# A change to a kernel

A Trainium2 kernel in raw Bass. Each change is traced through the code before it is run; then its result is given, and at the end why.

## The inputs

From the reference program:

~~~python
kernel_name = 'mk_dlrm_tower_d1_rec_r8_80fd6e'
~~~

The reference program's inputs, by name, type and shape:

~~~text
dense_ctx: float32 [2048, 16]
ids: int32 [2048, 27]
tbl_0: float32 [12500, 128]
tbl_1: float32 [1250, 128]
tbl_2: float32 [12500, 128]
tbl_3: float32 [12500, 128]
tbl_4: float32 [1250, 128]
tbl_5: float32 [1000, 128]
tbl_6: float32 [1000, 128]
tbl_7: float32 [125000, 128]
tbl_8: float32 [1000, 128]
tbl_9: float32 [1000, 128]
tbl_10: float32 [1000, 128]
tbl_11: float32 [1000, 128]
tbl_12: float32 [1000, 128]
tbl_13: float32 [1250, 128]
tbl_14: float32 [1000, 128]
tbl_15: float32 [1000, 128]
tbl_16: float32 [12500, 128]
tbl_17: float32 [1000, 128]
tbl_18: float32 [1250, 128]
tbl_19: float32 [1000, 128]
tbl_20: float32 [1250, 128]
tbl_21: float32 [1000, 128]
tbl_22: float32 [12500, 128]
tbl_23: float32 [12500, 128]
tbl_24: float32 [1000, 128]
tbl_25: float32 [12500, 128]
tbl_26: float32 [1000, 128]
W_top1: float32 [3823, 512]
b_top1: float32 [512]
W_top2: float32 [512, 256]
b_top2: float32 [256]
W_top3: float32 [256, 1]
~~~

## The kernel

This version passes the check below. Parts that the changes do not touch are left out, as marked.

~~~python
from contextlib import ExitStack
import concourse.bass as bass
from concourse import mybir
F32 = mybir.dt.float32
F32R = mybir.dt.float32r
I32 = mybir.dt.int32
ACT = mybir.ActivationFunctionType
ALU = mybir.AluOpType
P = 128
def pair_layout(features):
    deltas = (features - 1) // 2
    per_chunk = features // 3
    first_pair = features * P
    first_ctx = first_pair + features * (features - 1) // 2
    rows = []
    for c in range(3):
        for i in range(c * per_chunk, (c + 1) * per_chunk):
            for delta in range(1, deltas + 1):
                a, b = sorted((i, (i + delta) % features))
                rows.append(first_pair + a * features - a * (a + 1) // 2 + b - a - 1)
            rows.append(first_ctx + i)
    return rows
def dlrm_tower(nc, ids, ids_rows, fetch_ids, table_row, tables, ctx_rows, w_dense, w_pairs, b1_t, w2, b2, w3, eye, out):
    B, NF = ids.shape
    D = tables[0].shape[1]
    HID1 = w_dense.shape[1]
    HID2 = w2.shape[1]
    TILES = B // P
    CTX = ctx_rows.shape[1]
    assert D == P and B % P == 0 and TILES % 2 == 0 and TILES >= 6 and NF == 27
    assert HID1 == 512 and HID2 <= 512 and HID1 % P == 0
    DELTAS = (NF - 1) // 2
    ROWS_I = NF // 3
    assert CTX == NF
    ROW = DELTAS + 1
    K_PAIR = ROWS_I * ROW
    CHUNKS = NF + 3
    C1 = HID1 // P
    FEATS = 3
    GROUPS = NF // FEATS
    RING = 6
    SPLIT = 3
    SLOT = 32
    ROWS_Q = P // 4
    HALVES = 2
    ROUNDS = 4
    BLOCKS = ROWS_Q // ROUNDS
    WRAP = DELTAS
    WIDE = NF + WRAP - 1
    STAGES = 5
    SEQUENCE = [0, 1, 2, 3, 4, 5, 6, "pairs", 7, 8]
    LAST_SEQUENCE = [0, 1, 2, 3, 4, "pairs", 5, 6, 7, 8]
    LAST = TILES - 1
    ORDER = [(t, n) for t in range(TILES) for n in (LAST_SEQUENCE if t == LAST else SEQUENCE) if t or n != "pairs"]
    PICKED = NF - 1
    TABLE_AFTER = 15
    PICK_ROWS = tables[PICKED].shape[0] // PICK_CHUNKS
    assert PICK_ROWS * PICK_CHUNKS == tables[PICKED].shape[0] and PICK_ROWS <= P
    picked_t = ids_rows.rearrange("(t b) -> t b", b=2 * P)
    FETCHED = NF - 2
    FETCH_TILES = [4, 6, 9, 11, 14]
    FETCH_ROWS = tables[FETCHED].shape[0]
    LOADED = 32
    def picks_start(t):
        return t % 2 == 0
    def gathered_feats(t, g):
        if g < GROUPS - 1:
            return range(FEATS)
        return [k for k in range(FEATS) if g * FEATS + k != PICKED
                and not (g * FEATS + k == FETCHED and t in FETCH_TILES)]
# ... lines 71 to 73 left out
    with ExitStack() as ctx:
        def sb(name, shape, dt=F32):
            return ctx.enter_context(nc.sbuf_tensor(name, shape, dt))
        def pb(name, shape):
            return ctx.enter_context(nc.psum_tensor(name, shape, F32))
        def sem(name):
            return ctx.enter_context(nc.semaphore(name))
# ... lines 81 to 87 left out
        identity = sb("identity", [P, P])
        with nc.sbuf_tensor("w_stage", [P, STAGES, HID1], F32) as w_stage:
            pass
        with ExitStack() as late:
            def later(name, shape, dt):
                return late.enter_context(nc.sbuf_tensor(name, shape, dt))
# ... lines 94 to 96 left out
        with nc.sbuf_tensor("y_rows", [TILES, P], F32) as y_rows:
# ... lines 98 to 102 left out
        next_high = sb("next_high", [P, P], F32R)
        next_low = sb("next_low", [P, P], F32R)
        table_row_sb = sb("table_row_sb", [PICK_ROWS, PICK_CHUNKS], I32)
        idx = sb("idx", [P, TILES, NF], I32)
        fetch_ids_sb = sb("fetch_ids_sb", [TILES, P], I32)
        gathered = sb("gathered", [P, RING, FEATS, D])
        emb = [sb(f"emb_{k}", [P, P, SLOT]) for k in range(2)]
        emb_high = sb("emb_high", [P, SPLIT, FEATS, P], F32R)
        emb_low = sb("emb_low", [P, SPLIT, FEATS, P], F32R)
        emb_high_f32 = emb_high[:].bitcast(F32)
        ctx_sb = sb("ctx_sb", [P, 2, CTX])
        with ExitStack() as early:
            pick_first = early.enter_context(nc.sbuf_tensor("pick_first", [PICK_ROWS, PICK_CHUNKS, 2 * P], F32R))
            pick_ids_first = early.enter_context(nc.sbuf_tensor("pick_ids_first", [PICK_ROWS, 2 * P], I32))
        prod = sb("prod", [P, NF, ROWS_Q])
        products = sb("products", [P, WIDE, ROWS_Q])
        pairs = sb("pairs", [P, NF, ROW])
# ... lines 120 to 128 left out
        p_hid1 = [pb(f"p_hid1_{k}", [P, HID1]) for k in range(2)]
        p_group = [pb(f"p_group_{k}", [P, 4, P]) for k in range(2)]
        p_prod = pb("p_prod", [P, 2, 512])
        p_hid1_t = pb("p_hid1_t", [P, C1, P])
# ... lines 133 to 141 left out
        next_copied = sem("next_copied")
# ... lines 143 to 150 left out
        round_done = sem("round_done")
        pairs_transposed = sem("pairs_transposed")
        hid1_done = sem("hid1_done")
        hid1_transposed = sem("hid1_transposed")
        hid2_done = sem("hid2_done")
        w_high_done = sem("w_high_done")
        group_high_done = sem("group_high_done")
        group_copied = sem("group_copied")
        first_copied = sem("first_copied")
        inter_high_done = sem("inter_high_done")
        hid1_relu_done = sem("hid1_relu_done")
        hid1_high_done = sem("hid1_high_done")
        zeroed = sem("zeroed")
        w_low_done = sem("w_low_done")
        group_low_done = sem("group_low_done")
        second_copied = sem("second_copied")
        rows_done = sem("rows_done")
        ctx_used = sem("ctx_used")
        pairs_placed = sem("pairs_placed")
        inter_low_done = sem("inter_low_done")
        hid1_copied = sem("hid1_copied")
        hid1_low_done = sem("hid1_low_done")
# ... lines 173 to 176 left out
        last_placed = sem("last_placed")
        def wait(eng, s, value):
            if not isinstance(value, int) or value > 0:
                eng.wait_ge(s, value)
        W1_CHUNKS = [("w1", c, P if c < NF else K_PAIR) for c in range(CHUNKS)]
        W2_PAIRS = [("w2", c, P) for c in range(0, C1, 2)]
        TABLE_HALVES = [("table", h, PICK_ROWS) for h in range(2)]
        STAGED = W1_CHUNKS[:TABLE_AFTER] + TABLE_HALVES + W1_CHUNKS[TABLE_AFTER:] + W2_PAIRS
        EARLY = NF + len(TABLE_HALVES)
        pair_base = [c * K_PAIR for c in range(3)]
        def staged_upto(f):
            return f + len(TABLE_HALVES) * (f > TABLE_AFTER)
        CONSTS = 4
        def ring_slot(t, g):
            return (t * GROUPS + g) % RING
        def bank_of(t, n):
            return p_group[ORDER.index((t, n)) % 2][:, 0:FEATS, :]
        def next_bank_of(t):
            return p_group[ORDER.index((t, GROUPS - 1)) % 2][:, FEATS, :]
        def feats_in(t, g):
            return FEATS if g < GROUPS - 1 or picks_start(t) else FEATS - 1
        def occupant_before(t, n):
            return ORDER[ORDER.index((t, n)) - 2]
        last_prod_bank = [p_prod[:, 0, :], p_prod[:, 1, :], p_hid1[(LAST - 1) % 2][:],
                          p_hid1_t[:].rearrange("p c b -> p (c b)")]
        last_pairs_bank = [p_group[ORDER.index((LAST, GROUPS - 2)) % 2][:, 0, :], p_prod[:, 0, 0:P], p_prod[:, 1, 0:P]]
        last_hid1_t = [p_hid1_t, p_group[ORDER.index((LAST, GROUPS - 1)) % 2]]
        y_bank = p_group[ORDER.index((LAST, GROUPS - 2)) % 2][:, 0, :]
        def chunk_columns(c):
            return pairs[:, c * ROWS_I:(c + 1) * ROWS_I, :].rearrange("p i n -> p (i n)")
        def diagonals(first, rows):
            return bass.AP(products, first * (ROWS_Q + 1),
                           [[WIDE * ROWS_Q, P], [ROWS_Q + 1, rows], [ROWS_Q, DELTAS]])
        def round_products(t, r):
            bank = last_prod_bank[r] if t == LAST else p_prod[:, r % 2, :]
            return bank[:, 0:BLOCKS * 2 * NF].rearrange("p (k u c) -> p u c k", u=2, c=NF)
        def round_columns(r):
            return prod[:, :, r * BLOCKS:(r + 1) * BLOCKS]
        block = ctx.enter_context(nc.Block())
        @block.sync
        def _(sp):
            def load_weight(n):
                kind, c, rows = STAGED[n]
                wait(sp, w_low_done, n - STAGES + 1)
                slot = n % STAGES
                if kind == "w1" and c < NF:
# ... lines 223 to 234 left out
            def fetch_rows(n, b):
                t = FETCH_TILES[n]
                if b == 0 and n >= 2:
                    sp.wait_ge(group_transposed, FETCH_TILES[n - 2] * GROUPS + GROUPS)
                _, rows = nc.values_load_multi_w_load_instructions(
                    fetch_ids_sb[t:t + 1, b:b + LOADED], engines=[mybir.EngineType.SP], min_val=0, max_val=FETCH_ROWS - 1,
                    skip_runtime_bounds_check_because="ids are row numbers of the table")
                for k in range(LOADED):
                    sp.dma_start(fetched[b + k:b + k + 1, n % 2, :], tables[FETCHED][bass.ds(rows[k], 1), :]).then_inc(
                        rows_fetched[n % 2], 16)
            sp.dma_start(idx[:, 0:1, :], ids_t[:, 0:1, :]).then_inc(ids_loaded[0], 16)
            sp.dma_start(identity[:], eye).then_inc(identity_loaded, 16)
            for n in range(STAGES):
                load_weight(n)
# ... lines 249 to 282 left out
        def _(act):
            def weight_high(n):
                kind, c, rows = STAGED[n]
                slot = n % STAGES
                act.wait_ge(w_loaded[slot], (n // STAGES + 1) * 16)
                if kind == "w1":
                    dst, src = w1_high[0:rows, c, :], w_stage[0:rows, slot, :]
# ... lines 290 to 292 left out
                else:
                    dst = table_high[:].rearrange("p c d -> p (c d)")[:, c * HID1:(c + 1) * HID1]
                    src = w_stage[0:rows, slot, :]
                nc.scalar.activation(dst, src, ACT.Copy).then_inc(w_high_done, 1)
            def load_ctx(t):
                act.wait_ge(ctx_used, t - 1)
                act.dma_start(ctx_sb[:, t % 2, :], ctx_t[:, t, :]).then_inc(ctx_loaded[t % 2], 16)
            def load_pick_ids(t):
                act.wait_ge(w_low_done, len(STAGED))
                act.wait_ge(pick_done, t)
                act.dma_start(pick_ids[:], picked_t[t // 2].partition_broadcast(PICK_ROWS)).then_inc(pick_ids_loaded, 16)
            def copy_high(t, g):
                s = t * GROUPS + g
                n = feats_in(t, g)
                wait(act, group_used, s - SPLIT + 1)
                nc.scalar.activation(emb_high[:, s % SPLIT, 0:n, :], bank_of(t, g)[:, 0:n, :],
                                     ACT.Copy).then_inc(group_high_done, 1)
            def copy_next(t):
                wait(act, group_used, t * GROUPS)
                nc.scalar.activation(next_high[:], next_bank_of(t), ACT.Copy).then_inc(next_high_done, 1)
                wait(act, round_done, t * ROUNDS)
                nc.scalar.activation(emb[(t + 1) % 2][:, :, PICKED], next_bank_of(t), ACT.Copy).then_inc(next_copied, 1)
            def copy_whole(t, g):
                if g == 0:
                    wait(act, round_done, (t - 1) * ROUNDS)
                f0 = g * FEATS
                n = feats_in(t, g)
                nc.scalar.activation(emb[t % 2][:, :, f0:f0 + n].rearrange("p b f -> p f b"),
                                     bank_of(t, g)[:, 0:n, :], ACT.Copy).then_inc(group_copied, 1)
            def group_copies(t, g):
                if t == 0:
                    for n in range(staged_upto(FEATS * g), staged_upto(FEATS * (g + 1))):
                        weight_high(n)
                act.wait_ge(group_transposed, t * GROUPS + g + 1)
                if t == LAST and g == GROUPS - 1:
                    copy_whole(t, g)
                    copy_high(t, g)
                else:
                    copy_high(t, g)
                    copy_whole(t, g)
                if g == GROUPS - 1 and picks_start(t):
                    copy_next(t)
            def copy_first(t, r):
                act.wait_ge(round_done, t * ROUNDS + r + 1)
                wait(act, rows_done, 2 * t)
                nc.scalar.activation(round_columns(r), round_products(t, r)[:, 0], ACT.Copy).then_inc(first_copied, 1)
            def pairs_high(t):
                act.wait_ge(pairs_transposed, t + 1)
                wait(act, hid1_done, t)
                nc.scalar.activation(inter_high[:], bank_of(t + 1, "pairs"), ACT.Copy).then_inc(inter_high_done, 1)
            def last_place_ctx(t):
                act.wait_ge(pairs_transposed, t)
                act.wait_ge(ctx_loaded[t % 2], (t // 2 + 1) * 16)
                nc.scalar.activation(pairs[:, :, DELTAS], ctx_sb[:, t % 2, :], ACT.Copy).then_inc(last_placed, 1)
            def last_place_pairs(t):
                for c in range(3):
                    act.wait_ge(rows_done, 2 * t + min(c, 1) + 1)
                    nc.scalar.activation(pairs[:, c * ROWS_I:(c + 1) * ROWS_I, 0:DELTAS], diagonals(c * ROWS_I, ROWS_I),
                                         ACT.Copy).then_inc(last_placed, 1)
            def last_pairs_high(t):
                act.wait_ge(hid1_done, t)
                for c in range(3):
                    act.wait_ge(pairs_transposed, t + 1 + c)
                    nc.scalar.activation(inter_high[0:K_PAIR, c, :], last_pairs_bank[c][0:K_PAIR, :],
                                         ACT.Copy).then_inc(inter_high_done, 1)
            def relu1(t):
                act.wait_ge(hid1_transposed, t + 1)
                for c in range(C1):
                    nc.scalar.activation(hid1_t[:, c, :], p_hid1_t[:, c, :], ACT.Relu,
                                         bias=b1_sb[:, c:c + 1]).then_inc(hid1_relu_done, 1)
                act.wait_ge(hid1_relu_done, (t + 1) * C1)
                wait(act, hid2_done, t)
                nc.scalar.activation(hid1_high[:], hid1_t, ACT.Copy).then_inc(hid1_high_done, 1)
            def last_relu1(t):
                for c in range(C1):
                    half = c // (C1 // 2)
                    act.wait_ge(hid1_transposed, t + 1 + half)
                    nc.scalar.activation(hid1_t[:, c, :], last_hid1_t[half][:, c, :], ACT.Relu,
                                         bias=b1_sb[:, c:c + 1]).then_inc(hid1_relu_done, 1)
            group_copies(0, 0)
            group_copies(0, 1)
            for k, (t, n) in enumerate(ORDER):
                if n in (0, 1, 2, 3) and 1 <= t < LAST:
                    copy_first(t - 1, n)
                if t == LAST and n in (0, 1, 2):
                    for r in {0: (0, 1), 1: (2,), 2: (3,)}[n]:
                        copy_first(t - 1, r)
                if k + 2 < len(ORDER):
                    ahead_t, ahead = ORDER[k + 2]
                    if (ahead_t, ahead) == (LAST, GROUPS - 2):
                        relu1(LAST - 1)
                    if (ahead_t, ahead) == (LAST, GROUPS - 1):
                        last_place_ctx(LAST)
# ... lines 386 to 389 left out
                if n == 0 and t == 0:
                    act.wait_ge(consts_loaded, CONSTS * 16)
                if n == 0 and t >= 2:
                    relu1(t - 2)
                if t == 1 and n != "pairs" and EARLY + n < len(STAGED):
                    weight_high(EARLY + n)
                if n == 6 and 2 <= t + 1 < TILES:
                    load_ctx(t + 1)
                if n == 7 and t < LAST and picks_start(t + 1):
                    load_pick_ids(t + 1)
            for r in range(ROUNDS):
                copy_first(LAST, r)
            last_place_pairs(LAST)
            last_pairs_high(LAST)
            last_relu1(LAST)
        @block.vector
        def _(dve):
            def weight_low(n):
# ... lines 408 to 417 left out
                else:
                    dst = table_low[:].rearrange("p c d -> p (c d)")[:, c * HID1:(c + 1) * HID1]
                    src = w_stage[0:rows, slot, :]
                    high = table_high[:].bitcast(F32).rearrange("p c d -> p (c d)")[:, c * HID1:(c + 1) * HID1]
                nc.vector.tensor_tensor(dst, src, high, ALU.subtract).then_inc(w_low_done, 1)
            def group_low(t, g):
                s = t * GROUPS + g
                if t == 0:
                    for n in range(staged_upto(FEATS * g), staged_upto(FEATS * (g + 1))):
                        weight_low(n)
                dve.wait_ge(group_high_done, s + 1)
                dve.wait_ge(group_copied, s + 1)
                if g == GROUPS - 1 and picks_start(t):
                    dve.wait_ge(next_high_done, t // 2 + 1)
                    dve.wait_ge(next_copied, t // 2 + 1)
                    nc.vector.tensor_tensor(next_low[:], next_bank_of(t), next_high[:].bitcast(F32),
                                            ALU.subtract).then_inc(next_low_done, 1)
                n = feats_in(t, g)
                nc.vector.tensor_tensor(emb_low[:, s % SPLIT, 0:n, :], bank_of(t, g)[:, 0:n, :],
                                        emb_high_f32[:, s % SPLIT, 0:n, :], ALU.subtract).then_inc(group_low_done, 1)
            def copy_second(t, r):
                dve.wait_ge(first_copied, t * ROUNDS + r + 1)
                for h in range(HALVES):
                    rows = slice((2 * h + 1) * SLOT, (2 * h + 2) * SLOT)
                    nc.vector.tensor_copy(round_columns(r)[rows], round_products(t, r)[rows, 1]).then_inc(second_copied, 1)
            def products_to_rows(t):
                dve.wait_ge(second_copied, (t + 1) * ROUNDS * HALVES)
                wait(dve, pairs_placed, t)
                nc.vector.transpose(products[:, 0:NF - 1, :], prod[:, 1:NF, :]).then_inc(rows_done, 1)
                nc.vector.transpose(products[:, NF - 1:WIDE, :], prod[:, 0:WRAP, :]).then_inc(rows_done, 1)
                dve.wait_ge(rows_done, 2 * (t + 1))
                wait(dve, pairs_transposed, t)
                nc.vector.tensor_copy(pairs[:, :, 0:DELTAS], diagonals(0, NF)).then_inc(pairs_placed, 1)
                dve.wait_ge(ctx_loaded[t % 2], (t // 2 + 1) * 16)
                nc.vector.tensor_copy(pairs[:, :, DELTAS], ctx_sb[:, t % 2, :]).then_inc(ctx_used, 1)
            def last_products_to_rows(t):
                dve.wait_ge(second_copied, (t + 1) * ROUNDS * HALVES)
                dve.wait_ge(pairs_placed, t)
                nc.vector.transpose(products[:, 0:NF - 1, :], prod[:, 1:NF, :]).then_inc(rows_done, 1)
                nc.vector.transpose(products[:, NF - 1:WIDE, :], prod[:, 0:WRAP, :]).then_inc(rows_done, 1)
            def pairs_low(t):
                dve.wait_ge(inter_high_done, t + 1)
                nc.vector.tensor_tensor(inter_low[:], bank_of(t + 1, "pairs"), inter_high_f32,
                                        ALU.subtract).then_inc(inter_low_done, 1)
            def last_pairs_low(t):
                for c in range(3):
                    k = K_PAIR
                    dve.wait_ge(inter_high_done, t + 1 + c)
                    nc.vector.tensor_tensor(inter_low[0:k, c, :], last_pairs_bank[c][0:k, :],
                                            inter_high_f32[0:k, c, :], ALU.subtract).then_inc(inter_low_done, 1)
            def copy_hid1(t):
                dve.wait_ge(hid1_done, t + 1)
                wait(dve, hid1_low_done, t)
                nc.vector.tensor_copy(hid1[:], p_hid1[t % 2][:]).then_inc(hid1_copied, 1)
            def hid1_to_low(t):
                dve.wait_ge(hid1_high_done, t + 1)
                nc.vector.tensor_tensor(hid1_low[:], hid1_t, hid1_high_f32, ALU.subtract).then_inc(hid1_low_done, 1)
            def last_copy_hid1(t):
                dve.wait_ge(hid1_done, t + 1)
                dve.wait_ge(hid1_low_done, t)
                half = HID1 // 2
                for h in range(2):
                    nc.vector.tensor_copy(hid1[:, h * half:(h + 1) * half],
                                          p_hid1[t % 2][:, h * half:(h + 1) * half]).then_inc(hid1_copied, 1)
            def last_hid1_split(t):
                dve.wait_ge(hid2_done, t)
                for c in range(C1):
                    dve.wait_ge(hid1_relu_done, t * C1 + c + 1)
                    nc.vector.tensor_copy(hid1_high[:, c, :], hid1_t[:, c, :]).then_inc(hid1_high_done, 1)
                    dve.wait_ge(hid1_high_done, t + 1 + c)
                    nc.vector.tensor_tensor(hid1_low[:, c, :], hid1_t[:, c, :], hid1_high_f32[:, c, :],
                                            ALU.subtract).then_inc(hid1_low_done, 1)
            def make_pick(t, half):
                if half == 0:
                    dve.wait_ge(pick_ids_loaded, (t // 2 + 1) * 16)
                    wait(dve, pick_used, t // 2)
                onehot, numbers = (pick, pick_ids) if t else (pick_first, pick_ids_first)
                columns = slice(half * P, (half + 1) * P)
                rows = table_row_sb[:].unsqueeze(2).broadcast_to([PICK_ROWS, PICK_CHUNKS, P])
                ids_b = numbers[:, columns].unsqueeze(1).broadcast_to([PICK_ROWS, PICK_CHUNKS, P])
                nc.vector.tensor_tensor(onehot[:, :, columns], ids_b, rows, ALU.is_equal).then_inc(pick_done, 1)
            def layer3(t):
                dve.wait_ge(w_low_done, len(STAGED))
                dve.wait_ge(hid2_done, t + 1)
                wait(dve, y_ready, t)
                nc.vector.tensor_tensor(hid2[:], p_hid2[:, 0:HID2], b2_rows[:], ALU.add).then_inc(bias2_done, 1)
                dve.wait_ge(bias2_done, t + 1)
                nc.vector.scalar_tensor_tensor(out=hid2[:], in0=hid2[:], scalar=0.0, in1=w3_rows[:],
                                               op0=ALU.max, op1=ALU.mult,
                                               accum_out=y[:, t:t + 1]).then_inc(y_ready, 1)
            for e in emb:
                nc.vector.memset(e[:, :, NF:SLOT], 0.0).then_inc(zeroed, 1)
            dve.wait_ge(zeroed, 2)
            group_low(0, 0)
            group_low(0, 1)
            for k, (t, n) in enumerate(ORDER):
                if n in (0, 1, 2, 3) and 1 <= t < LAST:
                    copy_second(t - 1, n)
                if n == 3 and 1 <= t < LAST:
                    products_to_rows(t - 1)
                if t == LAST and n in (0, 1, 2):
                    for r in {0: (0, 1), 1: (2,), 2: (3,)}[n]:
                        copy_second(t - 1, r)
                    if n == 2:
                        products_to_rows(t - 1)
                if k + 2 < len(ORDER):
                    ahead_t, ahead = ORDER[k + 2]
                    if (ahead_t, ahead) == (LAST, GROUPS - 3):
                        copy_hid1(LAST - 1)
# ... lines 527 to 539 left out
                    layer3(t - 2)
                if n in (4, 5) and picks_start(t):
                    make_pick(t, n - 4)
                if n == "pairs" and t < LAST:
                    copy_hid1(t - 1)
            for r in range(ROUNDS):
                copy_second(LAST, r)
            last_products_to_rows(LAST)
            layer3(LAST - 1)
            last_pairs_low(LAST)
            last_copy_hid1(LAST)
            last_hid1_split(LAST)
            layer3(LAST)
            dve.wait_ge(y_transposed, 1)
            nc.vector.tensor_copy(y_rows[:], y_bank[0:TILES, :]).then_inc(y_copied, 1)
        @block.tensor
        def _(pe):
            def wait_for_bank(t, n):
                if ORDER.index((t, n)) < 2:
                    return
                before_t, before = occupant_before(t, n)
                if before == "pairs":
                    pe.wait_ge(inter_low_done, before_t)
                else:
                    pe.wait_ge(group_low_done, before_t * GROUPS + before + 1)
            def landings(t, g):
                groups = range((t * GROUPS + g) % RING, t * GROUPS + g + 1, RING)
                return sum(len(gathered_feats(n // GROUPS, n % GROUPS)) for n in groups)
            def pick_rows(t, dst):
                pe.wait_ge(pick_done, t + 2)
                pe.wait_ge(w_low_done, TABLE_AFTER + len(TABLE_HALVES))
                onehot = pick if t else pick_first
                for c in range(PICK_CHUNKS):
                    nc.tensor.matmul(dst, table_high[:, c, :], onehot[:, c, :], start=c == 0, stop=False)
                    last = nc.tensor.matmul(dst, table_low[:, c, :], onehot[:, c, :], start=False,
                                            stop=c == PICK_CHUNKS - 1)
                last.then_inc(pick_used, 1)
            def transpose_group(t, g):
                slot = ring_slot(t, g)
                wait_for_bank(t, g)
                if g == GROUPS - 1 and picks_start(t):
                    pick_rows(t, p_group[ORDER.index((t, g)) % 2][:, FEATS - 1:FEATS + 1, :])
                pe.wait_ge(group_gathered[slot], landings(t, g) * 16)
                for k in gathered_feats(t, g):
                    last = nc.tensor.transpose(bank_of(t, g)[:, k, :], gathered[:, slot, k, :], identity[:])
                if g == GROUPS - 1 and t in FETCH_TILES:
                    n = FETCH_TILES.index(t)
                    pe.wait_ge(rows_fetched[n % 2], (n // 2 + 1) * P * 16)
                    last = nc.tensor.transpose(bank_of(t, g)[:, FETCHED % FEATS, :], fetched[:, n % 2, :], identity[:])
                last.then_inc(group_transposed, 1)
            def by_sample(columns):
                return columns.rearrange("p (h k u) -> p h u k", h=HALVES, u=2)
            def transpose_pairs(t):
                pe.wait_ge(pairs_placed, t + 1)
                pe.wait_ge(ctx_used, t + 1)
                wait_for_bank(t + 1, "pairs")
                for c in range(3):
                    last = nc.tensor.transpose(by_sample(bank_of(t + 1, "pairs")[0:K_PAIR, c, :]), chunk_columns(c),
                                               identity[:])
                last.then_inc(pairs_transposed, 1)
            def last_transpose_pairs(t, chunks):
                for c in chunks:
                    pe.wait_ge(last_placed, 2 + c)
                    if c == 0:
                        pe.wait_ge(group_low_done, t * GROUPS + GROUPS - 1)
                    nc.tensor.transpose(by_sample(last_pairs_bank[c][0:K_PAIR, :]), chunk_columns(c),
                                        identity[:]).then_inc(pairs_transposed, 1)
            def three_passes(dst, high, low, w_high, w_low, start, stop):
                nc.tensor.matmul(dst, high, w_high, start=start, stop=False)
                nc.tensor.matmul(dst, high, w_low, start=False, stop=False)
                return nc.tensor.matmul(dst, low, w_high, start=False, stop=stop)
            def layer1_group(t, g, feats=range(FEATS)):
                s = t * GROUPS + g
                if g == 0:
                    wait(pe, hid1_copied, t - 1)
                pe.wait_ge(group_low_done, s + 1)
                if g == GROUPS - 1 and not picks_start(t):
                    pe.wait_ge(next_low_done, t // 2 + 1)
                for k in feats:
                    f = g * FEATS + k
                    if t == 0:
                        pe.wait_ge(w_low_done, staged_upto(f + 1))
                    if k < feats_in(t, g):
                        high, low = emb_high[:, s % SPLIT, k, :], emb_low[:, s % SPLIT, k, :]
# ... lines 624 to 626 left out
                if feats[-1] == FEATS - 1:
                    last.then_inc(group_used, 1)
            def layer1_pairs(t, by_chunk=False):
                for c in range(3):
                    if by_chunk or c == 0:
                        pe.wait_ge(inter_low_done, t + 1 + c)
                    k = K_PAIR
                    last = three_passes(p_hid1[t % 2][:], inter_high[0:k, c, :], inter_low[0:k, c, :],
                                        w1_high[0:k, NF + c, :], w1_low[0:k, NF + c, :], False,
                                        c == 2)
                last.then_inc(hid1_done, 1)
            def transpose_hid1(t):
                pe.wait_ge(hid1_copied, t + 1)
                wait(pe, hid1_relu_done, t * C1)
                for c in range(C1):
                    last = nc.tensor.transpose(p_hid1_t[:, c, :], hid1[:, c * P:(c + 1) * P], identity[:])
                last.then_inc(hid1_transposed, 1)
            def last_transpose_hid1(t):
                for half in range(2):
                    pe.wait_ge(hid1_copied, t + 1 + half)
                    for c in range(half * C1 // 2, (half + 1) * C1 // 2):
                        last = nc.tensor.transpose(last_hid1_t[half][:, c, :], hid1[:, c * P:(c + 1) * P],
                                                   identity[:])
                    last.then_inc(hid1_transposed, 1)
            def layer2(t, by_chunk=False):
                wait(pe, bias2_done, t)
                for c in range(C1):
                    if by_chunk or c == 0:
                        pe.wait_ge(hid1_low_done, t + 1 + c)
                    last = three_passes(p_hid2[:, 0:HID2], hid1_high[:, c, :], hid1_low[:, c, :],
                                        w2_high[:, c, :], w2_low[:, c, :], c == 0, c == C1 - 1)
                last.then_inc(hid2_done, 1)
            def pair_products(t, r):
                if r == 0:
                    pe.wait_ge(group_copied, (t + 1) * GROUPS)
                if t == LAST and r == 2:
                    pe.wait_ge(hid1_copied, LAST)
                elif t == LAST and r == 3:
                    pe.wait_ge(hid1_relu_done, LAST * C1)
                else:
                    wait(pe, second_copied, (t * ROUNDS + r - 1) * HALVES)
                bank = last_prod_bank[r] if t == LAST else p_prod[:, r % 2, :]
                for j in range(BLOCKS):
                    for h in range(HALVES):
                        b = h * 2 * ROWS_Q + 2 * (r * BLOCKS + j)
                        x = emb[t % 2][:, b:b + 2, :]
                        last = nc.tensor.matmul(
                            bank[h * 2 * SLOT:(h + 1) * 2 * SLOT, j * 2 * NF:(j + 1) * 2 * NF],
                            x.rearrange("p b f -> p (b f)"), x[:, :, 0:NF], start=True, stop=True)
                last.then_inc(round_done, 1)
            def tile(t):
                for n in SEQUENCE:
                    if (t, n) not in ORDER:
                        continue
                    ahead_t, ahead = ORDER[ORDER.index((t, n)) + 2]
                    if ahead == "pairs":
                        transpose_pairs(ahead_t - 1)
                    else:
                        transpose_group(ahead_t, ahead)
                    if n == "pairs":
                        if t == 1:
                            pe.wait_ge(w_low_done, len(STAGED))
                        layer1_pairs(t - 1)
                    else:
                        layer1_group(t, n)
                    if n in (0, 1, 2) and t >= 1:
                        pair_products(t - 1, n + 1)
                    if n == 3 and t >= 2:
                        layer2(t - 2)
                    if n == GROUPS - 1:
                        pair_products(t, 0)
                        if t >= 1:
                            transpose_hid1(t - 1)
            def last_tile(t):
# ... lines 701 to 731 left out
                layer2(t, by_chunk=True)
                pe.wait_ge(y_ready, TILES)
                nc.tensor.transpose(y_bank[0:TILES, :], y[:], identity[:]).then_inc(y_transposed, 1)
            pe.wait_ge(identity_loaded, 16)
            pe.wait_ge(zeroed, 2)
            transpose_group(0, 0)
            transpose_group(0, 1)
# ... lines 739 to 741 left out
N_TABLES = 27
PICK_CHUNKS = 8
def kernel(**inputs):
    import numpy as np
    import concourse.bacc as bacc
    from concourse.bass_utils import run_bass_kernel_spmd
    nc = bacc.Bacc("TRN2", target_bir_lowering=False, num_devices=1, dynamic_dma_scratch_size=2048)
    w1 = np.asarray(inputs["W_top1"])
    dense_ctx = np.asarray(inputs["dense_ctx"])
    pair_rows = pair_layout(N_TABLES)
    padding = N_TABLES - dense_ctx.shape[1]
    ctx_rows = np.pad(dense_ctx, ((0, 0), (0, padding))).reshape(-1, 2, P // 4, 2, N_TABLES)
    w_padded = np.concatenate([w1, np.zeros((padding, w1.shape[1]), w1.dtype)])
    arrays = {
        "ids": np.asarray(inputs["ids"]),
        "ids_rows": np.ascontiguousarray(np.asarray(inputs["ids"]).T[N_TABLES - 1]),
        "fetch_ids": np.ascontiguousarray(np.asarray(inputs["ids"]).T[N_TABLES - 2]),
        "table_row": np.arange(inputs[f"tbl_{N_TABLES - 1}"].shape[0], dtype=np.int32).reshape(PICK_CHUNKS, -1).T,
        "ctx_rows": np.ascontiguousarray(ctx_rows.transpose(0, 1, 3, 2, 4).reshape(-1, N_TABLES)),
        "w_dense": np.ascontiguousarray(w1[:N_TABLES * P]),
        "w_pairs": np.ascontiguousarray(w_padded[np.array(pair_rows)]),
        "b1_t": np.ascontiguousarray(np.asarray(inputs["b_top1"]).reshape(-1, P).T),
        "w2": np.asarray(inputs["W_top2"]),
        "b2": np.asarray(inputs["b_top2"]),
        "w3": np.asarray(inputs["W_top3"]).reshape(-1),
# ... lines 767 to 771 left out
    aps = {k[:-5]: nc.dram_tensor(k, v.shape, mybir.dt.from_np(v.dtype), kind="ExternalInput").ap()
           for k, v in arrays.items()}
    out = nc.dram_tensor("out_dram", (dense_ctx.shape[0], 1), F32, kind="ExternalOutput").ap()
# ... lines 775 to 779 left out
~~~

## The check

Each version is built for the chip and then run in the instruction-level simulator with its race detector on. The run must end, and the outputs must be finite and agree with the reference within bounds. A version can fail by a data race, a semaphore race, a deadlock, NaN or inf, wrong values, a read of memory that it has not written, or a refusal by the build. The simulator fills memory that was never written with NaN and refuses most reads of bytes that still belong to an earlier tile.

## Change 1, to the kernel above

~~~diff
--- before.py
+++ after.py
@@ -38,11 +38,11 @@
     C1 = HID1 // P
     FEATS = 3
     GROUPS = NF // FEATS
-    RING = 6
+    RING = 8
     SPLIT = 3
     SLOT = 32
     ROWS_Q = P // 4
-    HALVES = 2
+    QUARTERS = 4
     ROUNDS = 4
     BLOCKS = ROWS_Q // ROUNDS
     WRAP = DELTAS
@@ -106,7 +106,8 @@
         idx = sb("idx", [P, TILES, NF], I32)
         fetch_ids_sb = sb("fetch_ids_sb", [TILES, P], I32)
         gathered = sb("gathered", [P, RING, FEATS, D])
-        emb = [sb(f"emb_{k}", [P, P, SLOT]) for k in range(2)]
+        emb = [sb(f"emb_{k}", [P, P * NF + SLOT - NF]) for k in range(2)]
+        emb_rows = [e[:, 0:P * NF].rearrange("p (b f) -> p b f", f=NF) for e in emb]
         emb_high = sb("emb_high", [P, SPLIT, FEATS, P], F32R)
         emb_low = sb("emb_low", [P, SPLIT, FEATS, P], F32R)
         emb_high_f32 = emb_high[:].bitcast(F32)
@@ -156,14 +157,13 @@
         w_high_done = sem("w_high_done")
         group_high_done = sem("group_high_done")
         group_copied = sem("group_copied")
-        first_copied = sem("first_copied")
         inter_high_done = sem("inter_high_done")
         hid1_relu_done = sem("hid1_relu_done")
         hid1_high_done = sem("hid1_high_done")
         zeroed = sem("zeroed")
         w_low_done = sem("w_low_done")
         group_low_done = sem("group_low_done")
-        second_copied = sem("second_copied")
+        round_copied = sem("round_copied")
         rows_done = sem("rows_done")
         ctx_used = sem("ctx_used")
         pairs_placed = sem("pairs_placed")
@@ -197,8 +197,6 @@
             return FEATS if g < GROUPS - 1 or picks_start(t) else FEATS - 1
         def occupant_before(t, n):
             return ORDER[ORDER.index((t, n)) - 2]
-        last_prod_bank = [p_prod[:, 0, :], p_prod[:, 1, :], p_hid1[(LAST - 1) % 2][:],
-                          p_hid1_t[:].rearrange("p c b -> p (c b)")]
         last_pairs_bank = [p_group[ORDER.index((LAST, GROUPS - 2)) % 2][:, 0, :], p_prod[:, 0, 0:P], p_prod[:, 1, 0:P]]
         last_hid1_t = [p_hid1_t, p_group[ORDER.index((LAST, GROUPS - 1)) % 2]]
         y_bank = p_group[ORDER.index((LAST, GROUPS - 2)) % 2][:, 0, :]
@@ -207,9 +205,9 @@
         def diagonals(first, rows):
             return bass.AP(products, first * (ROWS_Q + 1),
                            [[WIDE * ROWS_Q, P], [ROWS_Q + 1, rows], [ROWS_Q, DELTAS]])
-        def round_products(t, r):
-            bank = last_prod_bank[r] if t == LAST else p_prod[:, r % 2, :]
-            return bank[:, 0:BLOCKS * 2 * NF].rearrange("p (k u c) -> p u c k", u=2, c=NF)
+        def round_products(r):
+            first = r // 2 * BLOCKS * NF
+            return p_prod[:, r % 2, first:first + BLOCKS * NF]
         def round_columns(r):
             return prod[:, :, r * BLOCKS:(r + 1) * BLOCKS]
         block = ctx.enter_context(nc.Block())
@@ -311,13 +309,13 @@
                 wait(act, group_used, t * GROUPS)
                 nc.scalar.activation(next_high[:], next_bank_of(t), ACT.Copy).then_inc(next_high_done, 1)
                 wait(act, round_done, t * ROUNDS)
-                nc.scalar.activation(emb[(t + 1) % 2][:, :, PICKED], next_bank_of(t), ACT.Copy).then_inc(next_copied, 1)
+                nc.scalar.activation(emb_rows[(t + 1) % 2][:, :, PICKED], next_bank_of(t), ACT.Copy).then_inc(next_copied, 1)
             def copy_whole(t, g):
                 if g == 0:
                     wait(act, round_done, (t - 1) * ROUNDS)
                 f0 = g * FEATS
                 n = feats_in(t, g)
-                nc.scalar.activation(emb[t % 2][:, :, f0:f0 + n].rearrange("p b f -> p f b"),
+                nc.scalar.activation(emb_rows[t % 2][:, :, f0:f0 + n].rearrange("p b f -> p f b"),
                                      bank_of(t, g)[:, 0:n, :], ACT.Copy).then_inc(group_copied, 1)
             def group_copies(t, g):
                 if t == 0:
@@ -332,10 +330,6 @@
                     copy_whole(t, g)
                 if g == GROUPS - 1 and picks_start(t):
                     copy_next(t)
-            def copy_first(t, r):
-                act.wait_ge(round_done, t * ROUNDS + r + 1)
-                wait(act, rows_done, 2 * t)
-                nc.scalar.activation(round_columns(r), round_products(t, r)[:, 0], ACT.Copy).then_inc(first_copied, 1)
             def pairs_high(t):
                 act.wait_ge(pairs_transposed, t + 1)
                 wait(act, hid1_done, t)
@@ -372,11 +366,6 @@
             group_copies(0, 0)
             group_copies(0, 1)
             for k, (t, n) in enumerate(ORDER):
-                if n in (0, 1, 2, 3) and 1 <= t < LAST:
-                    copy_first(t - 1, n)
-                if t == LAST and n in (0, 1, 2):
-                    for r in {0: (0, 1), 1: (2,), 2: (3,)}[n]:
-                        copy_first(t - 1, r)
                 if k + 2 < len(ORDER):
                     ahead_t, ahead = ORDER[k + 2]
                     if (ahead_t, ahead) == (LAST, GROUPS - 2):
@@ -397,8 +386,6 @@
                     load_ctx(t + 1)
                 if n == 7 and t < LAST and picks_start(t + 1):
                     load_pick_ids(t + 1)
-            for r in range(ROUNDS):
-                copy_first(LAST, r)
             last_place_pairs(LAST)
             last_pairs_high(LAST)
             last_relu1(LAST)
@@ -435,13 +422,13 @@
                 n = feats_in(t, g)
                 nc.vector.tensor_tensor(emb_low[:, s % SPLIT, 0:n, :], bank_of(t, g)[:, 0:n, :],
                                         emb_high_f32[:, s % SPLIT, 0:n, :], ALU.subtract).then_inc(group_low_done, 1)
-            def copy_second(t, r):
-                dve.wait_ge(first_copied, t * ROUNDS + r + 1)
-                for h in range(HALVES):
-                    rows = slice((2 * h + 1) * SLOT, (2 * h + 2) * SLOT)
-                    nc.vector.tensor_copy(round_columns(r)[rows], round_products(t, r)[rows, 1]).then_inc(second_copied, 1)
+            def copy_round(t, r):
+                dve.wait_ge(round_done, t * ROUNDS + r + 1)
+                wait(dve, rows_done, 2 * t)
+                nc.vector.tensor_copy(round_columns(r), round_products(r).rearrange("p (k c) -> p c k", c=NF)).then_inc(
+                    round_copied, 1)
             def products_to_rows(t):
-                dve.wait_ge(second_copied, (t + 1) * ROUNDS * HALVES)
+                dve.wait_ge(round_copied, (t + 1) * ROUNDS)
                 wait(dve, pairs_placed, t)
                 nc.vector.transpose(products[:, 0:NF - 1, :], prod[:, 1:NF, :]).then_inc(rows_done, 1)
                 nc.vector.transpose(products[:, NF - 1:WIDE, :], prod[:, 0:WRAP, :]).then_inc(rows_done, 1)
@@ -451,7 +438,7 @@
                 dve.wait_ge(ctx_loaded[t % 2], (t // 2 + 1) * 16)
                 nc.vector.tensor_copy(pairs[:, :, DELTAS], ctx_sb[:, t % 2, :]).then_inc(ctx_used, 1)
             def last_products_to_rows(t):
-                dve.wait_ge(second_copied, (t + 1) * ROUNDS * HALVES)
+                dve.wait_ge(round_copied, (t + 1) * ROUNDS)
                 dve.wait_ge(pairs_placed, t)
                 nc.vector.transpose(products[:, 0:NF - 1, :], prod[:, 1:NF, :]).then_inc(rows_done, 1)
                 nc.vector.transpose(products[:, NF - 1:WIDE, :], prod[:, 0:WRAP, :]).then_inc(rows_done, 1)
@@ -506,18 +493,18 @@
                                                op0=ALU.max, op1=ALU.mult,
                                                accum_out=y[:, t:t + 1]).then_inc(y_ready, 1)
             for e in emb:
-                nc.vector.memset(e[:, :, NF:SLOT], 0.0).then_inc(zeroed, 1)
+                nc.vector.memset(e[:, P * NF:], 0.0).then_inc(zeroed, 1)
             dve.wait_ge(zeroed, 2)
             group_low(0, 0)
             group_low(0, 1)
             for k, (t, n) in enumerate(ORDER):
                 if n in (0, 1, 2, 3) and 1 <= t < LAST:
-                    copy_second(t - 1, n)
+                    copy_round(t - 1, n)
                 if n == 3 and 1 <= t < LAST:
                     products_to_rows(t - 1)
                 if t == LAST and n in (0, 1, 2):
                     for r in {0: (0, 1), 1: (2,), 2: (3,)}[n]:
-                        copy_second(t - 1, r)
+                        copy_round(t - 1, r)
                     if n == 2:
                         products_to_rows(t - 1)
                 if k + 2 < len(ORDER):
@@ -543,7 +530,7 @@
                 if n == "pairs" and t < LAST:
                     copy_hid1(t - 1)
             for r in range(ROUNDS):
-                copy_second(LAST, r)
+                copy_round(LAST, r)
             last_products_to_rows(LAST)
             layer3(LAST - 1)
             last_pairs_low(LAST)
@@ -587,23 +574,19 @@
                     pe.wait_ge(rows_fetched[n % 2], (n // 2 + 1) * P * 16)
                     last = nc.tensor.transpose(bank_of(t, g)[:, FETCHED % FEATS, :], fetched[:, n % 2, :], identity[:])
                 last.then_inc(group_transposed, 1)
-            def by_sample(columns):
-                return columns.rearrange("p (h k u) -> p h u k", h=HALVES, u=2)
             def transpose_pairs(t):
                 pe.wait_ge(pairs_placed, t + 1)
                 pe.wait_ge(ctx_used, t + 1)
                 wait_for_bank(t + 1, "pairs")
                 for c in range(3):
-                    last = nc.tensor.transpose(by_sample(bank_of(t + 1, "pairs")[0:K_PAIR, c, :]), chunk_columns(c),
-                                               identity[:])
+                    last = nc.tensor.transpose(bank_of(t + 1, "pairs")[0:K_PAIR, c, :], chunk_columns(c), identity[:])
                 last.then_inc(pairs_transposed, 1)
             def last_transpose_pairs(t, chunks):
                 for c in chunks:
                     pe.wait_ge(last_placed, 2 + c)
                     if c == 0:
                         pe.wait_ge(group_low_done, t * GROUPS + GROUPS - 1)
-                    nc.tensor.transpose(by_sample(last_pairs_bank[c][0:K_PAIR, :]), chunk_columns(c),
-                                        identity[:]).then_inc(pairs_transposed, 1)
+                    nc.tensor.transpose(last_pairs_bank[c][0:K_PAIR, :], chunk_columns(c), identity[:]).then_inc(pairs_transposed, 1)
             def three_passes(dst, high, low, w_high, w_low, start, stop):
                 nc.tensor.matmul(dst, high, w_high, start=start, stop=False)
                 nc.tensor.matmul(dst, high, w_low, start=False, stop=False)
@@ -659,20 +642,13 @@
             def pair_products(t, r):
                 if r == 0:
                     pe.wait_ge(group_copied, (t + 1) * GROUPS)
-                if t == LAST and r == 2:
-                    pe.wait_ge(hid1_copied, LAST)
-                elif t == LAST and r == 3:
-                    pe.wait_ge(hid1_relu_done, LAST * C1)
-                else:
-                    wait(pe, second_copied, (t * ROUNDS + r - 1) * HALVES)
-                bank = last_prod_bank[r] if t == LAST else p_prod[:, r % 2, :]
+                wait(pe, round_copied, (t - 1) * ROUNDS + r + 1)
                 for j in range(BLOCKS):
-                    for h in range(HALVES):
-                        b = h * 2 * ROWS_Q + 2 * (r * BLOCKS + j)
-                        x = emb[t % 2][:, b:b + 2, :]
-                        last = nc.tensor.matmul(
-                            bank[h * 2 * SLOT:(h + 1) * 2 * SLOT, j * 2 * NF:(j + 1) * 2 * NF],
-                            x.rearrange("p b f -> p (b f)"), x[:, :, 0:NF], start=True, stop=True)
+                    for q in range(QUARTERS):
+                        b = q * ROWS_Q + r * BLOCKS + j
+                        last = nc.tensor.matmul(round_products(r)[q * SLOT:(q + 1) * SLOT, j * NF:(j + 1) * NF],
+                                                emb[t % 2][:, b * NF:b * NF + SLOT], emb_rows[t % 2][:, b, :],
+                                                start=True, stop=True)
                 last.then_inc(round_done, 1)
             def tile(t):
                 for n in SEQUENCE:
@@ -750,14 +726,14 @@
     dense_ctx = np.asarray(inputs["dense_ctx"])
     pair_rows = pair_layout(N_TABLES)
     padding = N_TABLES - dense_ctx.shape[1]
-    ctx_rows = np.pad(dense_ctx, ((0, 0), (0, padding))).reshape(-1, 2, P // 4, 2, N_TABLES)
+    ctx_rows = np.pad(dense_ctx, ((0, 0), (0, padding)))
     w_padded = np.concatenate([w1, np.zeros((padding, w1.shape[1]), w1.dtype)])
     arrays = {
         "ids": np.asarray(inputs["ids"]),
         "ids_rows": np.ascontiguousarray(np.asarray(inputs["ids"]).T[N_TABLES - 1]),
         "fetch_ids": np.ascontiguousarray(np.asarray(inputs["ids"]).T[N_TABLES - 2]),
         "table_row": np.arange(inputs[f"tbl_{N_TABLES - 1}"].shape[0], dtype=np.int32).reshape(PICK_CHUNKS, -1).T,
-        "ctx_rows": np.ascontiguousarray(ctx_rows.transpose(0, 1, 3, 2, 4).reshape(-1, N_TABLES)),
+        "ctx_rows": ctx_rows,
         "w_dense": np.ascontiguousarray(w1[:N_TABLES * P]),
         "w_pairs": np.ascontiguousarray(w_padded[np.array(pair_rows)]),
         "b1_t": np.ascontiguousarray(np.asarray(inputs["b_top1"]).reshape(-1, P).T),
~~~

### Trace

1. The hunks, in order.
 - `RING` goes from 6 to 8. This touches `gathered`, `ring_slot` and `landings`. `HALVES` is replaced by `QUARTERS = 4`.
 - `emb` becomes flat, 128*27+5 = 3461 floats per partition. `emb_rows` is its 27-wide view.
 - `first_copied` and `second_copied` go; `round_copied` arrives.
 - `last_prod_bank` goes. `round_products(r)` is now half `r // 2` of `p_prod` bank `r % 2`.
 - ACT: `copy_next` and `copy_whole` write through `emb_rows`; `copy_first` and its calls go.
 - DVE: `copy_round` replaces `copy_second`, the waits before the transposes change, and the memset covers five tail columns.
 - PE: `by_sample` goes, and `pair_products` has a new wait, new operands and a new output.
 - Host: `ctx_rows` stays in sample order.

2. Space. `gathered` grows by 2*3*128*4 = 3072 bytes. Each `emb` shrinks from 16384 to 13844 bytes, so the pair gives back 5080. The net is 2008 bytes less. The consumer side of the ring takes slot `(t*9+g) % 8` and counts landings with the same `RING`. The gather queue and the creation of `group_gathered` are in lines left out, so they carry no verdict.

3. Are all bytes of the stationary operand written? `emb[t % 2][:, b*NF:b*NF+SLOT]` covers 27 features of sample b and 5 of sample b+1. At b = 127 it covers 3429..3460, the last five being the memset tail. PE waits `zeroed >= 2`, and round 0 waits `group_copied, (t + 1) * GROUPS`. For odd t, feature 26 comes from `copy_next`; `group_low` at t-1 waits for `next_copied` before its increment, and PE waits for that increment in `layer1_group`. All bytes are written and finite.

4. Can ACT overwrite `emb` while it is read? `copy_whole(t, 0)` waits `round_done >= (t-1)*4`, which covers all rounds of tile t-2, the previous user of that buffer. `copy_next(t)` writes the buffer of t+1, last used by t-1, and waits `t*4`. The five extra columns belong to the same buffer, so these counts cover them.

5. Shapes and bounds of the product. Stationary is [128, 32], moving is [128, 27], and output is partitions 32q..32q+31 by 27 columns. Output starts are 0, 32, 64 and 96, which the Trainium skill's TensorE page gives as the column-tile starts. Halves start at column 0 and 216 and end at 216 and 432, inside 512. Every matmul has `start=True, stop=True`, so clearing bits elsewhere in the bank loses no sum.

6. Values. `prod[q*32+i, c, r*8+j]` is the product of features i and c of sample q*32+r*8+j. The 32x32 transposes give sample on the partition and i on the last axis. `diagonals` steps 33 per row and 32 per delta from column 0, so it reads i up to 26 and w up to 26+12 = 38, inside WIDE = 39. Rows 27..31, the mixed products, are never picked. Partitions are now in natural sample order, which agrees with unpermuted `ctx_rows` and with transposes without `by_sample`.

7. `prod` reuse. `copy_round` waits `rows_done >= 2t`, so the transposes of t-1 have landed before tile t writes. `products_to_rows` waits `(t+1)*4` copies. With the first `prod` write on DVE rather than ACT, is the storage shared with `pick_first` safe? The write waits `round_done >= 1`, incremented by a matmul issued after `pick_rows(0)`; matmuls complete in program order by the Trainium skill's TensorE page. `pick_ids_first` is read by DVE itself, and `pick_done` is waited by PE before those matmuls. This closes.

8. Waits lost with the removed blocks. For round s = 4t+r, the old wait was `(t * ROUNDS + r - 1) * HALVES`: all copies up to round s-2, the previous user of the same bank. The new wait is `round_copied >= (t-1)*4 + r + 1 = s-3`: all copies up to round s-4.
 Same bytes: round s writes bank s%2, half r//2, last used by s-4. Covered.
 Same bank: round s-2 (or s+2 of the rotation) lies in the other half, on all four quadrants. Its copy is not covered by this wait.

9. Does another wait cover it? Take t = 2, PE at item (2, 1), about to run `pair_products(1, 2)`, which writes bank 0, columns 216..431. Its wait is `round_copied >= 3`. DVE's read of bank 0, columns 0..215, is `copy_round(1, 0)`, increment number 5, at item (2, 0). Before the writes, PE waits in `transpose_group(2, 3)` for `group_low_done` of group (2, 1), and `layer1_group(2, 1)` for the same. DVE issued `group_low(2, 1)` as the item ahead of (1, 8), before `copy_round(1, 0)`. So neither wait implies the copy. The ring waits concern gathers, and no visible chain leads back from that copy. The two accesses are unordered.

10. First and last trips. For t = 0, round 2 at item (1, 1) has a wait value of -1, which is skipped, while `copy_round(0, 0)` sits at item (1, 0). The same gap opens there, the earliest one. For LAST = TILES-1, round 2 needs only 4*(LAST-1)+3 copies, all from the tile before; the old code moved rounds 2 and 3 to other banks and waited for those. Part of `last_tile` is left out, so its order is not used.

11. Do disjoint columns make it safe? The Trainium skill's PSUM page says a TensorE write and a VectorE read on one bank and quadrant collide even at different addresses, with an error and wrong data, and that guarding must be by bank and quadrant. The passing kernel keeps to this even between readers: `group_low` waits `group_copied` before reading a bank ACT reads. The old wait kept it for `p_prod`; the new one does not. In likely timing, a short DVE copy may finish during the 32 matmuls of round s-1, so only ordering, not time, exposes the gap.

12. Remaining places. The last pair transposes into `p_prod[:, 0, 0:P]` follow `last_placed`, which needs `rows_done` and thus all copies. No cycle appears: the new PE wait is weaker, and `copy_round` needs only `round_done` and its own queue's work.

13. Weighing. Layout, bounds, written bytes and values close. The one opening is PE writing one half of a `p_prod` bank with nothing ordering it after DVE's read of the other half, first at tile 0's round 2. The forecast is a PSUM bank conflict reported as a data race; the doubt is whether the check counts disjoint halves whose accesses rarely meet in time.

Verdict before the run: it fails with a data race (chance of passing: 42 in 100).

### Result

The version failed with a data race.

~~~text
PsumBankConflict: PSUM bank conflict (core 0): PE WRITE(p_prod) and the earlier DVE READ(p_prod) both use PSUM bank 4, partitions 0-31, and nothing orders them: the earlier instruction is DVE instruction #46 and engine PE is only synchronized with DVE instructions through #45.
Prior Instruction I-7034 : DVE TensorCopy wait:S[round_done]>=1 out=[dt.float32@prod_set:[[864, 128], [32, 27], [1, 8]]] in=[dt.float32@p_prod_set:[[1024, 128], [1, 27], [27, 8]]]  update:S[round_copied]++1
Current Instruction I-8330 :  PE Matmult out=[dt.float32@p_prod_set+216:[[1024, 32], [1, 27]]] in=[dt.float32@emb_0_set+432:[[3461, 128], [1, 27]], dt.float32@emb_0_set+432:[[3461, 128], [1, 32]]] start_tensor_calc=True stop_tensor_calc=True tile_size=(128, 32) tile_position=(0, 0) 
~~~

## Trying a fix

Steps 8 to 10 found this fault. The DVE read waiting `round_done>=1` is `copy_round(0, 0)`, instruction #46; PE knows only #45. The PE write at `p_prod_set+216`, reading `emb_0_set+432` (sample 16), is tile 0's round 2. It must wait for the copy of round s-2, by bank.

~~~diff
--- before.py
+++ after.py
@@ -643,5 +643,5 @@
                 if r == 0:
                     pe.wait_ge(group_copied, (t + 1) * GROUPS)
-                wait(pe, round_copied, (t - 1) * ROUNDS + r + 1)
+                wait(pe, round_copied, t * ROUNDS + r - 1)
                 for j in range(BLOCKS):
                     for q in range(QUARTERS):
~~~

Round s now waits for s-1 copies, so every read of its bank through round s-2 is complete. Except in the last tile, this is the old wait in units of one copy. The new risk is the last tile: rounds 2 and 3 now need copies that DVE issues after its loop, so a deadlock follows if left-out PE lines feed that loop later. The old waits suggest otherwise. A fault in the deeper ring or the tail could also have been hidden. Chance of passing: 87 in 100.

The patched version passed the check.

The run confirms that the count of s-1 copies ends the conflict and that the last tile does not deadlock, which the forecast could only guess from left-out PE lines; nothing was run on a chip. The patch cures the fault. It gives up the overlap of PE writing one half of a `p_prod` bank while DVE reads the other, and keeps the rest of the change. The printed code shows no other place to mend.

## Why change 1 failed

The deciding rule is in the Trainium skill's PSUM page: guard by bank × quadrant, not by address. Before the change, the wait on `second_copied` reached round s-2, and the last tile's rounds 2 and 3 used other banks with their own waits. The changed wait on `round_copied` reached only round s-4, and at tile 0's round 2, the reported write, nothing else ordered PE's write after DVE's read of round s-2 in the same bank. By that page, a TensorE write overlapping a VectorE read there raises an error and can corrupt the read, so a chip is exposed whenever the two overlap; not run.

The trace in hindsight. The forecast was right. Steps 8 to 11 decided it, and step 10 named the reported pair.

Step 10 has one false phrase: "all from the tile before". The count 4*(LAST-1)+3 is cumulative: 4*(LAST-1) copies belong to earlier tiles, at least 16 with TILES >= 6, and only three to tile LAST-1. The conclusion that none belongs to LAST stands.

Step 9 places `group_low(2, 1)` in the DVE loop partly through left-out lines; the message settles the missing order for tile 0. Step 13's doubt, whether disjoint halves count, is settled: the checker objects to the shared bank without needing a meeting in time. The patched version passed with no other change, which bears out the rest of step 13: layout, bounds, written bytes and values close.

To carry over. When a change packs more rounds into a PSUM bank or relaxes its reuse wait, recompute which copy the new count reaches, from the first rounds to the last. Require that count, or another wait, to cover every earlier read or write by another engine of the whole bank × quadrant, not only of the same bytes.
